# A change to a kernel

A Trainium2 kernel in raw Bass. Each change is traced through the code before it is run; then its result is given, and at the end why.

## The inputs

From the reference program:

~~~python
kernel_name = 'mk_flamingo_gated_d2_seqx_r4_0a4cf0'
~~~

The reference program's inputs, by name, type and shape:

~~~text
x: float32 [2, 1024, 256]
ctx_1024: float32 [2, 77, 256]
mask_BxS2_bf0: bool [2, 77]
g_xattn: float32 [2]
g_ffn: float32 [2]
L0_xattn_Wq: float32 [256, 256]
L0_xattn_bq: float32 [256]
L0_xattn_Wk: float32 [256, 256]
L0_xattn_bk: float32 [256]
L0_xattn_Wv: float32 [256, 256]
L0_xattn_bv: float32 [256]
L0_ffn_w_gate: float32 [768, 256]
L0_ffn_w_up: float32 [768, 256]
L0_ffn_w_down: float32 [256, 768]
L1_xattn_Wq: float32 [256, 256]
L1_xattn_bq: float32 [256]
L1_xattn_Wk: float32 [256, 256]
L1_xattn_bk: float32 [256]
L1_xattn_Wv: float32 [256, 256]
L1_xattn_bv: float32 [256]
L1_xattn_Wo: float32 [256, 256]
L1_xattn_bo: float32 [256]
L1_xattn_logit_scale: float32 [16]
L1_xattn_bias_table: float32 [257, 16]
L1_ffn_w_red: float32 [256, 16]
L1_ffn_wg: float32 [8, 16]
L1_ffn_W1: float32 [8, 256, 512]
L1_ffn_b1: float32 [8, 512]
L1_ffn_W2: float32 [8, 512, 256]
L1_ffn_b2: float32 [8, 256]
~~~

## The kernel

This version passes the check below. Parts that the changes do not touch are left out, as marked.

~~~python
import numpy as np
import concourse.bass as bass
from concourse import mybir
from contextlib import ExitStack
F32 = mybir.dt.float32
BF16 = mybir.dt.bfloat16
I16 = mybir.dt.int16
I32 = mybir.dt.int32
U8 = mybir.dt.uint8
ALU = mybir.AluOpType
ACT = mybir.ActivationFunctionType
AX = mybir.AxisListType
ds = bass.ds
P = 128
NB, S, D = 2, 1024, 256
NT = NB * S // P
TB = S // P
KEYS = 77
CH = D // P
H, HD = 16, 16
# ... lines 21 to 24 left out
VE = 2 * HD
F = 768
FJ = F // P
BLK = 32
QB = 512
NQB = NB * S // QB
HB = QB // 2
E, HID, G = 8, 512, 16
HJ = HID // P
NS = NT + E - 1
NP = NS // 2
# ... lines 36 to 43 stand in the diff
QMAX = 32767.0
# ... lines 45 to 50 stand in the diff
        self.ld_x = sem("ld_x")
        self.ld_x1 = sem("ld_x1")
# ... lines 53 to 56 left out
        self.ld_const = sem("ld_const")
        self.ld_w1 = sem("ld_w1")
# ... lines 59 to 65 stand in the diff
        self.ctxT_ps = sem("ctxT_ps")
        self.ctxT_sb = sem("ctxT_sb")
# ... lines 68 to 73 left out
        self.v0_ps = sem("v0_ps")
# ... lines 75 to 96 stand in the diff
        self.wstep_sb = sem("wstep_sb")
# ... lines 98 to 102 left out
        self.mv_a = sem("mv_a")
# ... lines 104 to 111 stand in the diff
        self.yT_ps = sem("yT_ps")
# ... lines 113 to 121 left out
        self.rstd_b = sem("rstd_b")
# ... lines 123 to 147 stand in the diff
        self.dn_ps = sem("dn_ps")
# ... lines 149 to 173 left out
        self.rstd_d = sem("rstd_d")
# ... lines 175 to 180 left out
        self.lx_sb = sem("lx_sb")
# ... lines 182 to 191 stand in the diff
        self.h_ps = sem("h_ps")
# ... lines 193 to 198 left out
        self.rows_out0 = sem("rows_out0")
        self.rows_out1 = sem("rows_out1")
# ... lines 201 to 204 left out
        self.pool_past = sem("pool_past")
class Chain:
    def __init__(self, eng, sem):
        self.eng, self.sem, self.base, self.n = eng, sem, 0, 0
# ... lines 209 to 212 left out
    def link(self, ins):
        self.eng.wait_ge(self.sem, self.mark(ins))
    def enter(self, i, per):
        self.done, self.per = self.base + self.n, per
        self.base, self.n = self.done + i * per, 0
    def leave(self, times):
        assert self.n == self.per, (self.n, self.per)
        self.base, self.n = self.done + times * self.per, 0
def flamingo_kernel(nc, a, out):
    ctx = ExitStack()
    with ctx:
        def sb(name, shape, dt=F32):
            return ctx.enter_context(nc.sbuf_tensor(name, shape, dt))
        def sem(name):
# ... lines 227 to 236 stand in the diff
        TMP = sb("tmp", [P, 6144])
# ... lines 238 to 240 left out
        def part(reg, off, shape, dt=F32):
            n = int(np.prod(shape[1:]))
            words = n if dt in (F32, I32) else n // 2
            v = reg[0:shape[0], off:off + words]
            if dt != F32:
                v = v.bitcast(dt)
            if len(shape) == 3:
                v = v.rearrange("p (a b) -> p a b", a=shape[1])
            if len(shape) == 4:
                v = v.rearrange("p (a b c) -> p a b c", a=shape[1], b=shape[2])
            return v
        ident = sb("ident", [P, P])
# ... lines 253 to 255 left out
        before = sb("before", [P, P], BF16)
        headof = sb("headof", [P, 8])
        expand = part(BIGU, 10880, [H, D])
# ... lines 259 to 269 stand in the diff
        CTX = part(BIGU, 8192, [KEYS, NB, D])
        WK0 = part(BIGU, 0, [P, CH, D])
# ... lines 272 to 302 left out
        amY = sb("amY", [P, NT])
        amG = sb("amG", [P, NQB * FJ])
        amU = sb("amU", [P, NQB * FJ])
        amZ = sb("amZ", [P, 2 * NQB])
        amP = sb("amP", [P, 2 * NQB])
        sc = sb("scalars", [P, 32])
# ... lines 309 to 314 left out
        WK1 = part(BIGU, 9280, [P, CH, D])
        WV1 = part(BIGU, 9792, [P, CH, D])
# ... lines 317 to 320 left out
        bv1 = part(BIGU, 10304, [1, D])
# ... lines 322 to 329 left out
        KBD = sb("k_blockdiag", [P, NB * CH * 8, KEYS])
        V1 = sb("v1", [KEYS, NB * H, VE])
# ... lines 332 to 350 left out
        WRT = part(BIGU, 11168, [G, D])
        wg = sb("wg", [E, G])
        wg2 = sb("wg2", [E, G])
        wgn = sb("wgn", [E, G])
        wss = sb("wss", [E, 3])
        WGNT = sb("wgnT", [G, E])
        GM = sb("gm", [P, CH, 32])
# ... lines 358 to 366 left out
        LM = sb("lm", [P, NT])
# ... lines 368 to 371 left out
        cnt_i = sb("cnt_i", [P, E], I32)
        tiles_e = sb("tiles_e", [P, E])
# ... lines 374 to 380 stand in the diff
        eslot = sb("eslot", [P, NS])
        EXPS = sb("exp_of_slot", [P, NS], I32)
        YW = YT[:, :, :].rearrange("p a b -> p (a b)")
        rb = [part(BIGG, 8192, [P, NP + 1, ROW]), part(BIGU, 8192, [P, NP, ROW])]
        ys = part(YW, 0, [P, 2, D])
        ysT = part(YW, 512, [P, 2, D])
        hb = part(YW, 1024, [P, 2, HID])
# ... lines 388 to 394 stand in the diff
            return t // TB * TB + (t - NEAR) % TB
# ... lines 396 to 400 left out
        def _(sp):
# ... lines 402 to 405 left out
            def row(v):
# ... lines 407 to 424 left out
            sp.dma_start(WK1, chunks(a["L1_xattn_Wk"])).then_inc(s.ld_l1, 16)
            sp.dma_start(WV1, chunks(a["L1_xattn_Wv"])).then_inc(s.ld_l1, 16)
# ... lines 427 to 430 left out
            sp.dma_start(bv1, row(a["L1_xattn_bv"])).then_inc(s.ld_l1, 16)
            sp.dma_start(bo1[:, :], row(a["L1_xattn_bo"]).to_broadcast([P, D])).then_inc(s.ld_l1, 16)
            sp.dma_start(ls[:, :], a["L1_xattn_logit_scale"].rearrange("(h a) -> h a", a=1)).then_inc(s.ld_l1, 16)
            mask = a["mask_BxS2_bf0"].rearrange("b k -> (b k)").rearrange("(a n) -> a n", a=1)
            sp.dma_start(keep8[:, :], mask.to_broadcast([P, NB * KEYS])).then_inc(s.ld_l1, 16)
            sp.dma_start(mrow8[:, :], mask).then_inc(s.ld_l1, 16)
            sp.dma_start(WR, chunks(a["L1_ffn_w_red"])).then_inc(s.ld_l1, 16)
# ... lines 438 to 446 stand in the diff
            sp.dma_start(CM[0:1, :, :], mask16).then_inc(s.ld_const, 16)
# ... lines 448 to 462 left out
                         a["L1_ffn_W2"].rearrange("e (c p) h -> p e c h", p=P)).then_inc(s.ld_w2, 16)
# ... lines 464 to 475 stand in the diff
            c.link(pool.memset(ident[:, :], 0.0))
            c.link(pool.memset(ones[:, :], 1.0))
            c.link(pool.affine_select(out=ident[:, :], in_=ident[:, :], compare_op=ALU.not_equal, fill=1.0,
                                      base=0, pattern=[[-1, P]], channel_multiplier=1))
            pool.tensor_copy(onesb[:, :], ones[:, :])
            c.link(pool.memset(flipb[:, :], 0.0))
            c.link(pool.affine_select(out=flipb[:, :], in_=flipb[:, :], compare_op=ALU.not_equal, fill=1.0,
                                      base=-(P - 1), pattern=[[1, P]], channel_multiplier=1))
# ... lines 484 to 487 left out
            c.link(pool.affine_select(out=headof[:, :], in_=ones[:, 0:8], compare_op=ALU.is_ge, fill=0.0,
                                      base=0, pattern=[[-HD, 8]], channel_multiplier=1))
            c.link(pool.affine_select(out=headof[:, :], in_=headof[:, :], compare_op=ALU.is_ge, fill=0.0,
                                      base=HD - 1, pattern=[[HD, 8]], channel_multiplier=-1))
            c.link(pool.memset(expand, 1.0))
            c.link(pool.affine_select(out=expand, in_=expand, compare_op=ALU.is_ge, fill=0.0,
                                      base=0, pattern=[[1, D]], channel_multiplier=-HD))
            c.link(pool.affine_select(out=expand, in_=expand, compare_op=ALU.is_ge, fill=0.0,
                                      base=HD - 1, pattern=[[-1, D]], channel_multiplier=HD))
            c.link(pool.affine_select(out=before[:, :], in_=onesb[:, :], compare_op=ALU.is_gt, fill=0.0,
                                      base=0, pattern=[[1, P]], channel_multiplier=-1))
# ... lines 499 to 512 stand in the diff
                c.link(pool.tensor_scalar(ve[:, :], mv[:, :, 1], EPS, None, ALU.add))
                pool.tensor_tensor(rstd[:, :], ve[:, :], mhalf[:, 0:4], ALU.pow).then_inc(done, 1)
            def rstds_of(a, b, ready, done, n):
                pool.wait_ge(ready, n)
                c.link(pool.tensor_scalar(ve4[:, a:b], mv4[:, a:b, 1], EPS, None, ALU.add))
                pool.tensor_tensor(rstd4[:, a:b], ve4[:, a:b], mhalf[:, a:b], ALU.pow).then_inc(done, 1)
            def quantised(n, part_):
                b = slice(48 * n, 48 * (n + 1))
                if part_ == 0:
# ... lines 522 to 524 left out
                    pool.tensor_tensor(WNI, WN[:, b, :], wrec[:, b].unsqueeze(2).to_broadcast([P, 48, BLK]),
                                       ALU.mult).then_inc(s.wsteps_sb, 1)
                else:
                    pool.wait_ge(s.wround_sb, n + 1)
                    (pool.tensor_tensor(WN[:, b, :], WNI, wscale[:, b].unsqueeze(2).to_broadcast([P, 48, BLK]),
                                              ALU.mult)).then_inc(s.wq_sb, 1)
            for b in range(NB):
                rstds_of(b * TB, (b + 1) * TB, s.mv_a, s.rstd_a, (b + 1) * TB)
            for g in range(NT // 4):
# ... lines 534 to 536 left out
                if g < 3:
# ... lines 538 to 548 stand in the diff
                pool.tensor_copy(mask16[:, b, :].rearrange("p (h k) -> p h k", h=H),
                                 mrow3[:, b, :].unsqueeze(1).to_broadcast([1, H, KEYS]))
# ... lines 551 to 559 left out
            c.link(pool.tensor_copy(ext[:, 0:MAXD - 1], tabT[:, 0:1].to_broadcast([H, MAXD - 1])))
# ... lines 561 to 567 stand in the diff
                for ci in range(CH):
                    n = (b * CH + ci) * 8
                    last = pool.tensor_tensor(KBD[:, n:n + 8, :],
# ... lines 571 to 579 stand in the diff
            c.leave(NT // 4)
            pool.wait_ge(s.wo_sb, 1)
            pool.wait_ge(s.y_c, NT)
            pool.tensor_tensor(X[:, :, 0:D], X[:, :, 0:D], bo1[:, :].unsqueeze(1).to_broadcast([P, NT, D]),
                               ALU.add).then_inc(s.bo_added, 1)
            for n in range(NEAR):
                pool.wait_ge(s.ld_near, 16 * (n + 1))
                for k in range(3):
                    ins = pool.tensor_copy(BN[:, 3 * n + k, :], bstage)
                    if k < 2:
                        c.link(ins)
                        c.link(pool.tensor_tensor(bstage, bstage, BN[:, 3 * n + k, :], ALU.subtract))
                ins.then_inc(s.near_sb, 1)
# ... lines 593 to 614 stand in the diff
        def _(act):
            c = Chain(act, s.act_step)
            def copy(out_, in_, ready, n, done, **k):
                act.wait_ge(ready, n)
                act.activation(out_, in_, ACT.Copy, **k).then_inc(done, 1)
            act.wait_ge(s.consts, 1)
            act.wait_ge(s.ld_l0, 16 * 9)
            act.activation(tg[:, :], gates[:, :], ACT.Tanh).then_inc(s.tg_sb, 1)
# ... lines 623 to 658 left out
            for g in range(3):
                copy(FW[:, (3 + g) * 512:(4 + g) * 512], pb[g], s.wT_ps, g + 1, s.wT_sb)
# ... lines 661 to 667 stand in the diff
                    copy(GT[:, j, ds(q * QB, QB)], pb[j], s.gu_ps, FJ * q + j + 1, s.gu_sb)
# ... lines 669 to 678 stand in the diff
            act.wait_ge(s.scal_g, 1)
            with act.Fori(0, NQB) as q:
                c.enter(q, 2)
                for h in range(2):
# ... lines 683 to 686 left out
                    act.activation(sig[:, h, :], ng[:, h, :], ACT.Sigmoid, scale=sc[:, 12:13]).then_inc(s.sig_done, 1)
# ... lines 688 to 754 left out
            for g in range(NT // 4 + 1):
# ... lines 756 to 760 left out
                if g:
                    if g > 2:
                        act.wait_ge(s.lg_ps, g - 2)
# ... lines 764 to 771 stand in the diff
                copy(ysT[:, u, :], pb[u][:, 0:D], s.ysT_ps, 2 * i + u + 1, s.ysT_sb)
            def gelu(u, i):
# ... lines 774 to 785 stand in the diff
                gelu(0, i)
                for u in nxt:
                    transposed(u, i + 1)
                if len(now) > 1:
# ... lines 790 to 796 stand in the diff
            step(NP, (0,), (), ())
        @block.vector
        def _(dve):
            c = Chain(dve, s.dve_step)
            def stats(tiles, ready, after=None):
                if after is not None:
                    dve.wait_ge(*after)
                    dve.sem_inc(s.dve_past, 1)
                marks = [c.mark(dve.bn_stats(stat[:, u, :], x)) for u, x in enumerate(tiles)]
                dve.wait_ge(s.dve_step, marks[3])
                dve.sem_inc(s.dve_past, 1)
                for u in range(4):
                    dve.bn_aggr(mv[:, u, :], stat[:, u, :]).then_inc(ready, 1)
# ... lines 810 to 828 left out
            def y_in(g):
                for t in range(4 * g, 4 * g + 4):
                    if g:
                        dve.wait_ge(s.yT_ps, t - 3)
                    dve.tensor_scalar(ya[:, t % 4, :], X[:, t, 0:D], mv4[:, t, 0:1], rstd4[:, t:t + 1],
                                      ALU.subtract, ALU.mult).then_inc(s.y_a, 1)
            def y2_in(g):
                dve.wait_ge(s.rstd_b, g + 1)
                for u in range(4):
                    if g:
                        dve.wait_ge(s.y2T_ps, 4 * g + u - 3)
                    normalise(u, y2a[:, u, :], X[:, 4 * g + u, 0:D]).then_inc(s.y_b, 1)
# ... lines 841 to 847 left out
            for ci in range(CH):
# ... lines 849 to 856 stand in the diff
            dve.wait_ge(s.ld_ffn, 16 * 3)
            for g in range(NT // 4):
# ... lines 859 to 871 left out
                for u in range(4):
                    x = X[:, 4 * g + u, 0:D]
                    dve.wait_ge(s.o0_ps, 4 * g + u + 1)
                    dve.scalar_tensor_tensor(x, pb[4 + u][:, 0:D], rden[:, u:u + 1], x,
                                             ALU.mult, ALU.add).then_inc(s.x1_done, 1)
# ... lines 877 to 880 left out
            def step_of(k, amax, unit):
# ... lines 882 to 884 left out
                else:
                    scalar(k, amax, ALU.mult, unit)
                    scalar(k, sc[:, k:k + 1], ALU.mult, 1.0 / QMAX, ALU.max, TINY)
# ... lines 888 to 895 stand in the diff
                dve.tensor_scalar(YT[:, :, q * QB:(q + 1) * QB], YT[:, :, q * QB:(q + 1) * QB], sc[:, 11:12], MAGIC,
                                  ALU.mult, ALU.add).then_inc(s.tq_y, 1)
            dve.wait_ge(s.els_sb, 1)
            dve.tensor_scalar(hscale[:, :], els[:, :], 4.0, HD ** -0.5, ALU.min, ALU.mult).then_inc(s.hsc_sb, 1)
            c.link(dve.tensor_tensor(wg2[:, :], wg[:, :], wg[:, :], ALU.mult))
            dve.tensor_reduce(wss[:, 0:1], wg2[:, :], AX.X, ALU.add).then_inc(s.wss_sb, 1)
# ... lines 902 to 904 left out
            dve.tensor_scalar(bo1[:, :], bo1[:, :], tg[:, 1:2], None, ALU.mult).then_inc(s.wo_sb, 1)
            with dve.Fori(0, NQB) as q:
                c.enter(q, FJ)
                for j in range(FJ):
                    dve.wait_ge(s.gu_sb, FJ + FJ * q + j + 1)
                    c.mark(dve.tensor_reduce(amG[:, ds(FJ * q + j, 1)], GT[:, j, ds(q * QB, QB)], AX.X, ALU.max,
# ... lines 911 to 920 stand in the diff
                                         bk1[:, ci:ci + 1], cscale[:, ci:ci + 1], ALU.add, ALU.mult))
            dve.tensor_tensor(K1T[:, :, :], K1T[:, :, :], keep.unsqueeze(1).to_broadcast([P, CH, NB * KEYS]),
                              ALU.mult).then_inc(s.k1_sb, 1)
            dve.wait_ge(s.wnorm_sb, 1)
# ... lines 925 to 931 stand in the diff
            def half(h):
# ... lines 933 to 937 left out
            def gated(q, h, mark):
                dve.wait_ge(s.dve_step, mark)
                dve.scalar_tensor_tensor(GT[:, half(h), ds(q * QB, QB)], sig[:, h, :].rearrange("p (j n) -> p j n", j=3),
                                         MAGIC / U16, ng[:, h, :].rearrange("p (j n) -> p j n", j=3),
                                         ALU.subtract, ALU.mult).then_inc(s.z_done, 1)
# ... lines 943 to 951 left out
            with dve.Fori(0, NQB) as q:
# ... lines 953 to 959 left out
                largest_up(q, 1)
# ... lines 961 to 973 stand in the diff
            with dve.Fori(0, NQB) as q:
                c.enter(q, 2)
                for h in range(2):
                    dve.wait_ge(s.nzu_done, 2 * q + h + 1)
                    dve.tensor_tensor(GT[:, half(h), ds(q * QB, QB)], nz[:, h, :].rearrange("p (j n) -> p j n", j=3),
                                      nu[:, h, :].rearrange("p (j n) -> p j n", j=3), ALU.mult).then_inc(s.p_done, 1)
                for h in range(2):
                    dve.wait_ge(s.p_done, 2 + 2 * q + h + 1)
                    c.mark(dve.tensor_reduce(amP[:, ds(2 * q + h, 1)], GT[:, half(h), ds(q * QB, QB)], AX.XY, ALU.max,
# ... lines 983 to 990 stand in the diff
                dve.tensor_scalar(b, b, sc[:, 20:21], MAGIC, ALU.mult, ALU.add).then_inc(s.tq_p, 1)
            scalar(21, sc[:, 19:20], ALU.mult, tg[:, 2:3])
            with dve.Fori(0, NT // 4) as i:
                c.enter(i, 4)
                t = 4 * i
                for u in range(4):
                    dve.wait_ge(s.dn_ps, t + u + 1)
                    dve.scalar_tensor_tensor(rows(t + u), pb[u][:, 0:D], sc[:, 21:22], rows(t + u),
                                             ALU.mult, ALU.add).then_inc(s.x2_done, 1)
# ... lines 1000 to 1054 left out
            def router_in(a, b):
                for p in range(a, b):
                    t = tile_at(p)
                    dve.wait_ge(s.rstd_d, 1 if p < TB else 2 if p < NT - NEAR else 3)
                    if p >= 4:
# ... lines 1060 to 1072 stand in the diff
            dve.tensor_copy(LGB[:, :, NEAR:TB, :], lg[:, :, 0:TB - NEAR, 0:E])
            c.link(dve.tensor_copy(LGB[:, :, 0:NEAR, :], lg[:, :, TB - NEAR:TB, 0:E]))
            c.link(dve.tensor_reduce(LM[:, :], LG, AX.X, ALU.max))
            LMB = LM[:, :].unsqueeze(2).to_broadcast([P, NT, E])
            dve.tensor_tensor(LX, LG, LMB, ALU.subtract).then_inc(s.lx_sb, 1)
# ... lines 1078 to 1081 left out
            dve.tensor_copy(OHB[:, :, :], OH).then_inc(s.oh_sb, 1)
# ... lines 1083 to 1089 stand in the diff
            c.link(dve.tensor_scalar(cnt_i[:, :], cnt_i[:, :], 7, None, ALU.arith_shift_right))
# ... lines 1091 to 1095 left out
            c.link(dve.tensor_tensor(CUM, pb[0][:, 0:NT * E].rearrange("p (t e) -> p t e", e=E),
# ... lines 1097 to 1108 stand in the diff
                e = dve.value_load(EXPS[0:1, ds(2 * i + u, 1)], min_val=0, max_val=E - 1)
                dve.wait_ge(s.h_ps, 2 * i + u + 1)
                dve.tensor_tensor(hb[:, u, :], pb[2 + u], B1[:, ds(e * HID, HID)], ALU.add).then_inc(s.hb_sb, 1)
# ... lines 1112 to 1114 left out
            def result(u, i, first=False):
                row = rb[u][:, ds(i, 1), :].rearrange("p a c -> p (a c)")
# ... lines 1117 to 1126 stand in the diff
                    bias1(u, i)
                for u in prev:
                    result(u, i - 1, first)
# ... lines 1130 to 1137 stand in the diff
            c.leave(1)
# ... lines 1139 to 1147 left out
        def _(pe):
            def mm(out_, lhsT, rhs, first, last):
                return pe.matmul(out_, lhsT=lhsT, rhs=rhs, start=first, stop=last)
# ... lines 1151 to 1162 left out
            def keysT(ps, w, done):
                for dj in range(CH):
                    for ci in range(CH):
                        ins = mm(ps[:, dj * NB * KEYS:(dj + 1) * NB * KEYS], w[:, ci, dj * P:(dj + 1) * P],
                                 CTXT[:, ci, :], ci == 0, ci == CH - 1)
                ins.then_inc(done, 1)
            def values(ps, w, bias, done):
                for b in range(NB):
                    for ci in range(CH):
                        mm(ps[0:KEYS, b * D:(b + 1) * D], CTXT[:, ci, b * KEYS:(b + 1) * KEYS], w[:, ci, :], ci == 0, False)
                    ins = mm(ps[0:KEYS, b * D:(b + 1) * D], ones[0:1, 0:KEYS], bias, False, True)
                ins.then_inc(done, 1)
# ... lines 1175 to 1237 left out
            def layer1_operands():
# ... lines 1239 to 1245 left out
                pe.wait_ge(s.pool_consts, 1)
# ... lines 1247 to 1265 stand in the diff
            for n, w in enumerate((WGT, WUT)):
# ... lines 1267 to 1417 left out
            for t in range(NT - 1):
                n = NT - 1 - t
# ... lines 1420 to 1426 stand in the diff
            W1f = W1.rearrange("p n h -> p (n h)")
# ... lines 1428 to 1487 left out
~~~

## The check

Each version is built for the chip and then run in the instruction-level simulator with its race detector on. The run must end, and the outputs must be finite and agree with the reference within bounds. A version can fail by a data race, a semaphore race, a deadlock, NaN or inf, wrong values, a read of memory that it has not written, or a refusal by the build. The simulator fills memory that was never written with NaN and refuses most reads of bytes that still belong to an earlier tile.

## Change 1, to the kernel above

~~~diff
--- before.py
+++ after.py
@@ -36,8 +36,9 @@
 MAXD = 128
 NEAR = 2
 EXT = NEAR * P + KEYS - 1
-ROW = D + 4
-NMR, RSTD, COEF, IDC = D, D + 1, D + 2, D + 3
+ROW = D + 2
+NMR, RSTD = D, D + 1
+KINDS = 5
 EPS = 1e-5
 MAGIC = 1.5 * 2.0 ** 23
 U16 = 2.0 ** 16
@@ -45,6 +46,10 @@
 TINY = 1e-12
 NEG = -(2.0 ** 126)
 NOWHERE = 1 << 20
+GATHERS = (1, 1, 2, 4, 7, 8)
+AHEAD = 8
+MX, MG, MZ, MU, MP = 1, 2, 3, 4, 5
+CSC, K1, V1S, WRT_, WGT_, GMS = 1, 2, 3, 4, 5, 6
 class Signals:
     def __init__(self, sem):
         self.ld_l0 = sem("ld_l0")
@@ -59,7 +64,6 @@
         self.ld_w2 = sem("ld_w2")
         self.ld_b1 = sem("ld_b1")
         self.ld_b2 = sem("ld_b2")
-        self.pads_written = sem("pads_written")
         self.ext_stored = sem("ext_stored")
         self.consts = sem("consts")
         self.pool_consts = sem("pool_consts")
@@ -75,22 +79,17 @@
         self.v0_sb = sem("v0_sb")
         self.els_sb = sem("els_sb")
         self.hsc_sb = sem("hsc_sb")
-        self.csc_ps = sem("csc_ps")
-        self.k1_ps = sem("k1_ps")
+        self.l1_ps = sem("l1_ps")
         self.csc_sb = sem("csc_sb")
         self.k1_sb = sem("k1_sb")
-        self.v1_ps = sem("v1_ps")
         self.v1_sb = sem("v1_sb")
         self.kbd_sb = sem("kbd_sb")
         self.ext_sb = sem("ext_sb")
-        self.wrT_ps = sem("wrT_ps")
         self.wrT_sb = sem("wrT_sb")
         self.wss_sb = sem("wss_sb")
         self.wnorm_sb = sem("wnorm_sb")
         self.wgn_sb = sem("wgn_sb")
-        self.wgT_ps = sem("wgT_ps")
         self.wgT_sb = sem("wgT_sb")
-        self.gm_ps = sem("gm_ps")
         self.gm_sb = sem("gm_sb")
         self.tg_sb = sem("tg_sb")
         self.wo_sb = sem("wo_sb")
@@ -104,8 +103,6 @@
         self.rstd_a = sem("rstd_a")
         self.keep_sb = sem("keep_sb")
         self.slots_sb = sem("slots_sb")
-        self.am_u = sem("am_u")
-        self.ar_u = sem("ar_u")
         self.wn_sb = sem("wn_sb")
         self.scal_u = sem("scal_u")
         self.y_a = sem("y_a")
@@ -123,25 +120,19 @@
         self.y_b = sem("y_b")
         self.y2T_ps = sem("y2T_ps")
         self.y2T_sb = sem("y2T_sb")
-        self.ax_sb = sem("ax_sb")
-        self.ar_x = sem("ar_x")
+        self.am_sb = sem("am_sb")
+        self.ar_sb = sem("ar_sb")
         self.scal_x = sem("scal_x")
         self.tq_y = sem("tq_y")
         self.nq = sem("nq")
         self.gu_ps = sem("gu_ps")
         self.gu_sb = sem("gu_sb")
-        self.am_g = sem("am_g")
-        self.ar_g = sem("ar_g")
         self.scal_g = sem("scal_g")
         self.sig_done = sem("sig_done")
         self.z_done = sem("z_done")
-        self.am_z = sem("am_z")
-        self.ar_z = sem("ar_z")
         self.scal_z = sem("scal_z")
         self.nzu_done = sem("nzu_done")
         self.p_done = sem("p_done")
-        self.am_p = sem("am_p")
-        self.ar_p = sem("ar_p")
         self.scal_p = sem("scal_p")
         self.tq_p = sem("tq_p")
         self.no_done = sem("no_done")
@@ -182,10 +173,17 @@
         self.ex_sb = sem("ex_sb")
         self.oh_sb = sem("oh_sb")
         self.cnt_ps = sem("cnt_ps")
-        self.pos_sb = sem("pos_sb")
-        self.scattered = sem("scattered")
-        self.rows_in = sem("rows_in")
-        self.more_rows_in = sem("more_rows_in")
+        self.ln_row = sem("ln_row")
+        self.row_stored0 = sem("row_stored0")
+        self.row_stored1 = sem("row_stored1")
+        self.row_stored2 = sem("row_stored2")
+        self.coef_sb = sem("coef_sb")
+        self.vals_sb = sem("vals_sb")
+        self.place_sb = sem("place_sb")
+        self.at_row_sb = sem("at_row_sb")
+        self.owner_ps = sem("owner_ps")
+        self.owner_sb = sem("owner_sb")
+        self.gathered = [sem(f"gathered{n}") for n in range(len(GATHERS))]
         self.ys_sb = sem("ys_sb")
         self.ysT_ps = sem("ysT_ps")
         self.ysT_sb = sem("ysT_sb")
@@ -227,10 +225,9 @@
             return ctx.enter_context(nc.semaphore(name))
         bank = [ctx.enter_context(nc.psum_tensor(f"bank{i}", [P, 512], F32)) for i in range(8)]
         pb = [b[:, :] for b in bank]
-        rows_d = nc.dram_tensor("sorted_rows", [NS * P, ROW], F32).ap()
+        rows_d = nc.dram_tensor("token_rows", [NT * P, ROW], F32).ap()
         ext_d = nc.dram_tensor("bias_by_distance", [H, EXT], F32).ap()
         X = sb("x_rows", [P, NT, ROW])
-        XI = X[:, :, :].bitcast(I32)
         YT = sb("yT", [P, CH, NB * S])
         BIGG = sb("big_g", [P, FJ * NB * S])
         BIGU = sb("big_u", [P, FJ * NB * S])
@@ -259,11 +256,17 @@
         mhalf = sb("mhalf", [P, NT])
         half = sb("half", [E, 1])
         warm = sb("warm", [1, 1])
-        ids = sb("ids", [P, NT], I32)
+        lane_i = part(BIGG, 4608, [P, P], I32)
+        lane = sb("lane", [P, P], BF16)
+        turn_i = part(BIGG, 4864, [P, NT], I32)
+        self_i = part(BIGG, 4896, [P, NT], I32)
+        vals = sb("vals", [P, NT, KINDS], BF16)
+        rest = sb("rest", [P, NT])
         earlier = sb("earlier", [P, E, E])
-        slot_i = part(BIGG, 4608, [P, NS, E - 1], I32)
+        slot_i = part(BIGG, 4928, [P, NS, E - 1], I32)
         slot = sb("slot", [P, NS, E - 1])
-        rank_i = part(BIGG, 4800, [P, E], I32)
+        nth = sb("nth", [P, NS])
+        rank_i = part(BIGG, 5120, [P, E], I32)
         rank = sb("rank", [P, E])
         gates = sb("gates", [P, 4])
         tg = sb("tg", [P, 4])
@@ -374,7 +377,20 @@
         start_e = sb("start_e", [P, E])
         start128 = sb("start128", [P, E])
         pos_i = sb("pos_i", [P, NT], I32)
-        rid = sb("row_ids", [P, 2], I32)
+        rem_i = sb("rem_i", [P, NT], I32)
+        rem = sb("rem", [P, NT], BF16)
+        quo = sb("quo", [P, NT])
+        coef = sb("coef", [P, NT])
+        IN_SLOT = part(BIGU, 8832, [P, NT, NS])
+        PLACE = part(BIGU, 9216, [P, NT, KINDS * NS], BF16)
+        AT_ROW = part(BIGU, 10240, [P, NT, P], BF16)
+        KW = KBD[:, :, :].rearrange("p n k -> p (n k)")
+        owner = part(KW, 0, [P, KINDS, NS])
+        tok = part(KW, 128, [P, NS])
+        gone = part(KW, 160, [P, NS])
+        gid = part(KW, 192, [P, NS], I32)
+        sid = part(KW, 224, [P, NS], I32)
+        coef_s = part(KW, 256, [P, NS])
         mv4 = sb("mv4", [P, NT, 2])
         ve4 = sb("ve4", [P, NT])
         rstd4 = sb("rstd4", [P, NT])
@@ -388,7 +404,6 @@
         hT = part(YW, 2048, [P, 2, HID])
         res = part(YW, 3072, [P, 2, D])
         ob = part(YW, 3584, [P, 2, D])
-        pad = part(BIGG, 4864, [P, ROW])
         NPB = TB // 2
         FAR = NPB - NEAR // 2
         def position(t):
@@ -438,9 +453,6 @@
             sp.dma_start(wg[:, :], a["L1_ffn_wg"]).then_inc(s.ld_l1, 16)
             sp.dma_start(tab0[:, :], a["L1_xattn_bias_table"][0:1, :]).then_inc(s.ld_l1, 16)
             sp.dma_start(tabT, a["L1_xattn_bias_table"].rearrange("r h -> h r"), allow_slow_non_contiguous=True).then_inc(s.ld_ext, 16)
-            sp.wait_ge(s.pool_consts, 1)
-            sp.dma_start(rows_d.rearrange("(t p) c -> p t c", p=P),
-                         pad.unsqueeze(1).to_broadcast([P, NS, ROW])).then_inc(s.pads_written, 16)
             sp.wait_ge(s.ext_sb, 1)
             sp.dma_start(ext_d, ext).then_inc(s.ext_stored, 16)
             sp.wait_ge(s.const_sb, 1)
@@ -464,12 +476,12 @@
             sp.dma_start(B1, row(a["L1_ffn_b1"].rearrange("e h -> (e h)")).to_broadcast([P, E * HID])).then_inc(s.ld_b1, 16)
             sp.wait_ge(s.x3_done, NT)
             sp.dma_start(B2, row(a["L1_ffn_b2"].rearrange("e h -> (e h)")).to_broadcast([P, E * D])).then_inc(s.ld_b2, 16)
-            sp.wait_ge(s.scattered, 16 * NT)
             rows_t = rows_d.rearrange("(t p) c -> p t c", p=P)
-            for u in range(2):
-                sp.dma_start(rb[u][:, 0, :], rows_t[:, u, :]).then_inc(s.rows_in, 16)
-            for u in range(2):
-                sp.dma_start(rb[u][:, 1:, :], rows_t[:, 2 + u::2, :]).then_inc(s.more_rows_in, 16)
+            sp.wait_ge(s.ln_row, 1)
+            sp.dma_start(rows_t[:, 0:TB, :], X[:, 0:TB, :]).then_inc(s.row_stored0, 16)
+            sp.dma_start(rows_t[:, TB + NEAR:NT, :], X[:, TB + NEAR:NT, :]).then_inc(s.row_stored1, 16)
+            sp.wait_ge(s.ln_row, 2)
+            sp.dma_start(rows_t[:, TB:TB + NEAR, :], X[:, TB:TB + NEAR, :]).then_inc(s.row_stored2, 16)
         @block.gpsimd
         def _(pool):
             c = Chain(pool, s.pool_step)
@@ -499,14 +511,17 @@
             c.link(pool.affine_select(out=earlier[:, :, :], in_=ones[:, 0:E * E].rearrange("p (a b) -> p a b", a=E),
                                       compare_op=ALU.is_gt, fill=0.0, base=0, pattern=[[1, E], [-1, E]],
                                       channel_multiplier=0))
-            c.link(pool.iota(ids[:, :], pattern=[[P, NT]], base=0, channel_multiplier=1))
+            c.link(pool.iota(lane_i, pattern=[[1, P]], base=0, channel_multiplier=0))
+            c.link(pool.iota(turn_i, pattern=[[1, NT]], base=1, channel_multiplier=0))
+            c.link(pool.iota(self_i, pattern=[[0, NT]], base=0, channel_multiplier=1))
             c.link(pool.iota(slot_i, pattern=[[1, NS], [0, E - 1]], base=0, channel_multiplier=0))
             c.link(pool.iota(rank_i, pattern=[[-1, E]], base=E, channel_multiplier=0))
             pool.tensor_copy(slot[:, :, :], slot_i)
-            pool.tensor_copy(rank[:, :], rank_i)
-            c.link(pool.memset(pad, 0.0))
-            pool.iota(pad[:, IDC:IDC + 1].bitcast(I32), pattern=[[0, 1]], base=NOWHERE,
-                      channel_multiplier=0).then_inc(s.pool_consts, 1)
+            pool.tensor_copy(nth[:, :], slot_i[:, :, 0])
+            pool.tensor_copy(lane[:, :], lane_i)
+            pool.tensor_copy(vals[:, :, 0], turn_i)
+            pool.tensor_copy(vals[:, :, 1], self_i)
+            pool.tensor_copy(rank[:, :], rank_i).then_inc(s.pool_consts, 1)
             def rstds(t, mv_ready, done, per):
                 pool.wait_ge(mv_ready, t + 4)
                 pool.sem_inc(s.pool_past, 1)
@@ -538,11 +553,12 @@
                     quantised(g, 0)
             pool.wait_ge(s.ld_l1, 16 * 14)
             pool.tensor_scalar(keep, keep8[:, :], -1.0, 1.0, ALU.mult, ALU.add).then_inc(s.keep_sb, 1)
-            def all_max(k, ready, done):
-                pool.wait_ge(ready, 1)
+            def all_max(n):
+                pool.wait_ge(s.am_sb, n)
+                k = 2 * (n - 1)
                 pool.partition_all_reduce(sc[:, k + 1:k + 2], sc[:, k:k + 1], P,
-                                          bass.bass_isa.ReduceOp.max).then_inc(done, 1)
-            all_max(0, s.ax_sb, s.ar_x)
+                                          bass.bass_isa.ReduceOp.max).then_inc(s.ar_sb, 1)
+            all_max(MX)
             c.link(pool.tensor_scalar(mrow, mrow8[:, :], NEG, None, ALU.mult))
             mrow3 = mrow.rearrange("p (b k) -> p b k", b=NB)
             for b in range(NB):
@@ -561,7 +577,7 @@
             pool.tensor_copy(ext[:, MAXD - 1:EXT], tabT[:, 0:EXT - MAXD + 1]).then_inc(s.ext_sb, 1)
             pool.wait_ge(s.wss_sb, 1)
             pool.tensor_tensor(wss[:, 1:2], wss[:, 0:1], half[:, :], ALU.pow).then_inc(s.wnorm_sb, 1)
-            all_max(2, s.am_g, s.ar_g)
+            all_max(MG)
             pool.wait_ge(s.k1_sb, 1)
             K1B = K1T[:, :, :].rearrange("p c (b k) -> p c b k", b=NB)
             for b in range(NB):
@@ -571,9 +587,9 @@
                                               K1B[:, ci, b, :].unsqueeze(1).to_broadcast([P, 8, KEYS]),
                                               headof[:, :].unsqueeze(2).to_broadcast([P, 8, KEYS]), ALU.mult)
             last.then_inc(s.kbd_sb, 1)
-            all_max(4, s.am_z, s.ar_z)
-            all_max(6, s.am_u, s.ar_u)
-            all_max(8, s.am_p, s.ar_p)
+            all_max(MZ)
+            all_max(MU)
+            all_max(MP)
             with pool.Fori(0, NT // 4) as i:
                 c.enter(i, 1)
                 rstds(4 * i, s.mv_c, s.rstd_c, 1)
@@ -593,22 +609,32 @@
             rstds_of(0, TB, s.mv_d, s.rstd_d, TB)
             rstds_of(TB + NEAR, NT, s.mv_d, s.rstd_d, NT - NEAR)
             rstds_of(TB, TB + NEAR, s.mv_d, s.rstd_d, NT)
-            pool.wait_ge(s.pads_written, 16)
-            pool.wait_ge(s.pos_sb, 1)
-            for t in range(NT):
-                pool.indirect_dma_start(rows_d, bass.IndirectOffsetOnAxis(pos_i[:, t:t + 1], 0),
-                                        X[:, t, :], None).then_inc(s.scattered, 16)
-            def rows_out(u, t):
+            pool.wait_ge(s.coef_sb, 1)
+            c.link(pool.tensor_copy(vals[:, :, 2], coef[:, :]))
+            c.link(pool.tensor_tensor(rest[:, :], coef[:, :], vals[:, :, 2], ALU.subtract))
+            c.link(pool.tensor_copy(vals[:, :, 3], rest[:, :]))
+            c.link(pool.tensor_tensor(rest[:, :], rest[:, :], vals[:, :, 3], ALU.subtract))
+            pool.tensor_copy(vals[:, :, 4], rest[:, :]).then_inc(s.vals_sb, 1)
+            chunk = [n for n, k in enumerate(GATHERS) for _ in range(k)]
+            def gather(t):
+                pool.indirect_dma_start(rb[t % 2][:, t // 2, :], None, rows_d,
+                                        bass.IndirectOffsetOnAxis(gid[:, t:t + 1], 0)).then_inc(s.gathered[chunk[t]], 16)
+            def rows_out(t):
                 pool.wait_ge(s.res_sb, 2 + t + 1)
-                pool.sem_inc(s.pool_past, 1)
                 pool.indirect_dma_start(out.rearrange("b s d -> (b s) d"),
-                                        bass.IndirectOffsetOnAxis(rid[:, u:u + 1], 0),
-                                        res[:, u, :], None, bounds_check=NB * S - 1,
-                                        oob_is_err=False).then_inc(s.rows_out0 if u == 0 else s.rows_out1, 16)
-            with pool.Fori(0, NS // 2) as i:
-                rows_out(0, 2 * i)
-                rows_out(1, 2 * i + 1)
-            rows_out(0, NS - 1)
+                                        bass.IndirectOffsetOnAxis(sid[:, t:t + 1], 0),
+                                        res[:, t % 2, :], None, bounds_check=NB * S - 1,
+                                        oob_is_err=False).then_inc(s.rows_out0 if t % 2 == 0 else s.rows_out1, 16)
+            pool.wait_ge(s.row_stored0, 16)
+            pool.wait_ge(s.row_stored1, 16)
+            pool.wait_ge(s.row_stored2, 16)
+            pool.wait_ge(s.owner_sb, 1)
+            for t in range(AHEAD):
+                gather(t)
+            for t in range(NS):
+                rows_out(t)
+                if t + AHEAD < NS:
+                    gather(t + AHEAD)
             pool.wait_ge(s.rows_out0, 16 * (NS // 2 + 1))
             pool.wait_ge(s.rows_out1, 16 * (NS // 2))
         @block.scalar
@@ -661,7 +687,7 @@
             for q in range(NQB):
                 copy(YT[:, :, q * QB:(q + 1) * QB], YT[:, :, q * QB:(q + 1) * QB], s.tq_y, q + 1, s.nq, bias=-MAGIC)
             act.sem_inc(s.gu_sb, FJ)
-            act.wait_ge(s.pads_written, 16)
+            act.wait_ge(s.pool_consts, 1)
             act.wait_ge(s.wq_sb, 3)
             with act.Fori(0, NQB) as q:
                 for j in range(FJ):
@@ -669,10 +695,10 @@
             for g in range(6):
                 w = g if g < 3 else g + 3
                 copy(FW[:, w * 512:(w + 1) * 512], pb[(2, 3, 4)[g % 3]], s.wT_ps, 3 + g + 1, s.wT_sb)
-            copy(V1[:, :, 0:HD], pb[7][0:KEYS, :].rearrange("p (n d) -> p n d", d=HD), s.v1_ps, 1, s.v1_sb)
-            copy(WRT, pb[0][0:G, 0:D], s.wrT_ps, 1, s.wrT_sb)
-            copy(WGNT[:, :], pb[0][0:G, D:D + E], s.wgT_ps, 1, s.wgT_sb)
-            copy(GM[:, :, 0:E], pb[1][:, 0:CH * E].rearrange("p (c e) -> p c e", c=CH), s.gm_ps, 1, s.gm_sb)
+            copy(V1[:, :, 0:HD], pb[7][0:KEYS, :].rearrange("p (n d) -> p n d", d=HD), s.l1_ps, V1S, s.v1_sb)
+            copy(WRT, pb[0][0:G, 0:D], s.l1_ps, WRT_, s.wrT_sb)
+            copy(WGNT[:, :], pb[0][0:G, D:D + E], s.l1_ps, WGT_, s.wgT_sb)
+            copy(GM[:, :, 0:E], pb[1][:, 0:CH * E].rearrange("p (c e) -> p c e", c=CH), s.l1_ps, GMS, s.gm_sb)
             act.activation(warm[:, :], warm[:, :], ACT.Sigmoid)
             act.wait_ge(s.ld_const, 16 * 7)
             act.wait_ge(s.ext_stored, 16)
@@ -764,8 +790,12 @@
                     copy(lT[:, (g - 1) % 2, :], pb[4 + (g - 1) % 2][:, 0:P], s.lT_ps, g, s.lT_sb)
             act.wait_ge(s.lx_sb, 1)
             act.activation(LX, LX, ACT.Exp).then_inc(s.ex_sb, 1)
+            firsts = [sum(GATHERS[:n]) for n in range(len(GATHERS))]
             def normalised(u, i):
-                row = rb[u][:, ds(i, 1), :].rearrange("p a c -> p (a c)")
+                if 2 * i + u in firsts:
+                    n = firsts.index(2 * i + u)
+                    act.wait_ge(s.gathered[n], 16 * GATHERS[n])
+                row = rb[u][:, i, :]
                 act.activation(ys[:, u, :], row[:, 0:D], ACT.Identity, scale=row[:, RSTD:RSTD + 1],
                                bias=row[:, NMR:NMR + 1]).then_inc(s.ys_sb, 1)
             def transposed(u, i):
@@ -774,12 +804,10 @@
                 act.wait_ge(s.hb_sb, 2 * i + u + 1)
                 act.activation(hb[:, u, :], hb[:, u, :], ACT.Gelu).then_inc(s.gelu_sb, 1)
             act.activation(warm[:, :], warm[:, :], ACT.Gelu)
-            act.wait_ge(s.rows_in, 16 * 2)
             for u in range(2):
                 normalised(u, 0)
             for u in range(2):
                 transposed(u, 0)
-            act.wait_ge(s.more_rows_in, 16 * 2)
             for u in range(2):
                 normalised(u, 1)
             def step(i, now, nxt, nxt2):
@@ -790,7 +818,7 @@
                     gelu(1, i)
                 for u in nxt2:
                     normalised(u, i + 2)
-            with act.Fori(0, NP - 2) as i:
+            for i in range(NP - 2):
                 step(i, (0, 1), (0, 1), (0, 1))
             step(NP - 2, (0, 1), (0, 1), (0,))
             step(NP - 1, (0, 1), (0,), ())
@@ -849,8 +877,6 @@
                 ins = dve.tensor_scalar(K0T[:, ci, :], pb[2][:, ci * NB * KEYS:(ci + 1) * NB * KEYS],
                                         bk0[:, ci:ci + 1], D ** -0.5, ALU.add, ALU.mult)
             ins.then_inc(s.k0_sb, 1)
-            dve.wait_ge(s.pool_consts, 1)
-            dve.tensor_copy(XI[:, :, IDC], ids[:, :])
             dve.wait_ge(s.rstd_a, 1)
             y_in(0)
             moments0(1)
@@ -888,8 +914,8 @@
                     c.link(dve.reciprocal(sc[:, k + 1:k + 2], sc[:, k:k + 1]))
                     scalar(k + 1, sc[:, k + 1:k + 2], ALU.mult, unit)
             dve.wait_ge(s.dve_step, c.base + c.n)
-            dve.tensor_reduce(sc[:, 0:1], amY[:, :], AX.X, ALU.max).then_inc(s.ax_sb, 1)
-            dve.wait_ge(s.ar_x, 1)
+            dve.tensor_reduce(sc[:, 0:1], amY[:, :], AX.X, ALU.max).then_inc(s.am_sb, 1)
+            dve.wait_ge(s.ar_sb, MX)
             step_of(10, sc[:, 1:2], None)
             dve.wait_ge(s.y2T_sb, NT)
             for q in range(NQB):
@@ -911,10 +937,10 @@
                                              apply_absolute_value=True))
             c.leave(NQB)
             dve.wait_ge(s.dve_step, c.base)
-            dve.tensor_reduce(sc[:, 2:3], amG[:, :], AX.X, ALU.max).then_inc(s.am_g, 1)
-            dve.wait_ge(s.csc_ps, 1)
+            dve.tensor_reduce(sc[:, 2:3], amG[:, :], AX.X, ALU.max).then_inc(s.am_sb, 1)
+            dve.wait_ge(s.l1_ps, CSC)
             c.link(dve.tensor_copy(cscale[:, :], pb[5][:, 0:CH]))
-            dve.wait_ge(s.k1_ps, 1)
+            dve.wait_ge(s.l1_ps, K1)
             dve.wait_ge(s.keep_sb, 1)
             for ci in range(CH):
                 c.link(dve.tensor_scalar(K1T[:, ci, :], pb[6][:, ci * NB * KEYS:(ci + 1) * NB * KEYS],
@@ -925,7 +951,7 @@
             c.link(dve.tensor_scalar(wss[:, 1:2], wss[:, 1:2], 1e-4, None, ALU.max))
             c.link(dve.reciprocal(wss[:, 2:3], wss[:, 1:2]))
             dve.tensor_scalar(wgn[:, :], wg[:, :], wss[:, 2:3], None, ALU.mult).then_inc(s.wgn_sb, 1)
-            dve.wait_ge(s.ar_g, 1)
+            dve.wait_ge(s.ar_sb, MG)
             step_of(12, sc[:, 3:4], sc[:, 10:11])
             dve.sem_inc(s.z_done, 2)
             dve.sem_inc(s.scal_g, 1)
@@ -961,13 +987,13 @@
                 largest_gated(q, 1)
             c.leave(NQB)
             dve.wait_ge(s.dve_step, c.base)
-            dve.tensor_reduce(sc[:, 4:5], amZ[:, :], AX.X, ALU.max).then_inc(s.am_z, 1)
-            dve.tensor_reduce(sc[:, 6:7], amU[:, :], AX.X, ALU.max).then_inc(s.am_u, 1)
-            dve.wait_ge(s.ar_z, 1)
+            dve.tensor_reduce(sc[:, 4:5], amZ[:, :], AX.X, ALU.max).then_inc(s.am_sb, 1)
+            dve.tensor_reduce(sc[:, 6:7], amU[:, :], AX.X, ALU.max).then_inc(s.am_sb, 1)
+            dve.wait_ge(s.ar_sb, MZ)
             dve.sem_inc(s.p_done, 2)
             step_of(14, sc[:, 5:6], sc[:, 12:13])
             dve.sem_inc(s.scal_z, 1)
-            dve.wait_ge(s.ar_u, 1)
+            dve.wait_ge(s.ar_sb, MU)
             step_of(16, sc[:, 7:8], sc[:, 10:11])
             dve.sem_inc(s.scal_u, 1)
             scalar(18, sc[:, 14:15], ALU.mult, sc[:, 16:17])
@@ -983,8 +1009,8 @@
                                              apply_absolute_value=True))
             c.leave(NQB)
             dve.wait_ge(s.dve_step, c.base)
-            dve.tensor_reduce(sc[:, 8:9], amP[:, :], AX.X, ALU.max).then_inc(s.am_p, 1)
-            dve.wait_ge(s.ar_p, 1)
+            dve.tensor_reduce(sc[:, 8:9], amP[:, :], AX.X, ALU.max).then_inc(s.am_sb, 1)
+            dve.wait_ge(s.ar_sb, MP)
             step_of(19, sc[:, 9:10], sc[:, 18:19])
             with dve.Fori(0, 2 * NQB) as q:
                 b = GT[:, :, ds(q * HB, HB)]
@@ -1060,13 +1086,21 @@
                         dve.wait_ge(s.y4T_ps, p - 3)
                     dve.tensor_scalar(y4[:, p % 4, :], X[:, t, 0:D], mv4[:, t, 0:1], rstd4[:, t:t + 1],
                                       ALU.subtract, ALU.mult).then_inc(s.y_d, 1)
+            def ln_rows(a, b):
+                dve.tensor_copy(X[:, a:b, RSTD], rstd4[:, a:b])
+                return dve.scalar_tensor_tensor(X[:, a:b, NMR], mv4[:, a:b, 0], -1.0, rstd4[:, a:b],
+                                                ALU.mult, ALU.mult)
             dve.wait_ge(s.near_sb, NEAR)
             router_in(0, 4)
             residual(NT - 2, (NB - 1) * TB, 1)
             moments(NT - 2, (NB - 1) * TB)
-            router_in(4, NT)
-            dve.tensor_copy(X[:, :, RSTD], rstd4[:, :])
-            dve.scalar_tensor_tensor(X[:, :, NMR], mv4[:, :, 0], -1.0, rstd4[:, :], ALU.mult, ALU.mult)
+            dve.wait_ge(s.rstd_d, 2)
+            ln_rows(0, TB)
+            ln_rows(TB + NEAR, NT).then_inc(s.ln_row, 1)
+            router_in(4, NT - NEAR)
+            dve.wait_ge(s.rstd_d, 3)
+            ln_rows(TB, TB + NEAR).then_inc(s.ln_row, 1)
+            router_in(NT - NEAR, NT)
             dve.wait_ge(s.lg_ps, NT // 4)
             lg = pb[6][:, 0:NT * 32].rearrange("p (b t e) -> p b t e", b=NB, t=TB)
             LGB = LG.rearrange("p (b t) e -> p b t e", b=NB)
@@ -1083,7 +1117,7 @@
             dve.wait_ge(s.ex_sb, 1)
             c.link(dve.tensor_reduce(LM[:, :], LX, AX.X, ALU.add))
             c.link(dve.reciprocal(LM[:, :], LM[:, :]))
-            dve.tensor_scalar(X[:, :, COEF], LM[:, :], tg[:, 3:4], None, ALU.mult)
+            dve.tensor_scalar(coef[:, :], LM[:, :], tg[:, 3:4], None, ALU.mult).then_inc(s.coef_sb, 1)
             dve.wait_ge(s.cnt_ps, 1)
             c.link(dve.tensor_reduce(tot[:, :], pb[1][:, 0:NT * E].rearrange("p (t e) -> p e t", e=E), AX.X, ALU.add))
             c.link(dve.tensor_scalar(cnt_i[:, :], tot[:, :], float(P - 1), None, ALU.add))
@@ -1097,12 +1131,35 @@
                                      start128[:, :].unsqueeze(1).to_broadcast([P, NT, E]), ALU.add))
             c.link(dve.tensor_tensor(CUM, CUM, OH, ALU.mult))
             c.link(dve.tensor_reduce(LM[:, :], CUM, AX.X, ALU.add))
-            dve.tensor_copy(pos_i[:, :], LM[:, :]).then_inc(s.pos_sb, 1)
+            c.link(dve.tensor_copy(pos_i[:, :], LM[:, :]))
+            c.link(dve.tensor_scalar(rem_i[:, :], pos_i[:, :], P - 1, None, ALU.bitwise_and))
+            c.link(dve.tensor_scalar(pos_i[:, :], pos_i[:, :], 7, None, ALU.arith_shift_right))
+            c.link(dve.tensor_copy(rem[:, :], rem_i[:, :]))
+            c.link(dve.tensor_copy(quo[:, :], pos_i[:, :]))
+            c.link(dve.tensor_tensor(IN_SLOT, nth[:, :].unsqueeze(1).to_broadcast([P, NT, NS]),
+                                     quo[:, :].unsqueeze(2).to_broadcast([P, NT, NS]), ALU.is_equal))
+            dve.wait_ge(s.vals_sb, 1)
+            dve.tensor_tensor(PLACE.rearrange("p t (k n) -> p t k n", k=KINDS),
+                              IN_SLOT.unsqueeze(2).to_broadcast([P, NT, KINDS, NS]),
+                              vals[:, :, :].unsqueeze(3).to_broadcast([P, NT, KINDS, NS]),
+                              ALU.mult).then_inc(s.place_sb, 1)
+            for g in range(NT // 4):
+                dve.tensor_tensor(AT_ROW[:, 4 * g:4 * g + 4, :], lane[:, :].unsqueeze(1).to_broadcast([P, 4, P]),
+                                  rem[:, 4 * g:4 * g + 4].unsqueeze(2).to_broadcast([P, 4, P]),
+                                  ALU.is_equal).then_inc(s.at_row_sb, 1)
             c.link(dve.tensor_tensor(slot[:, :, :], slot[:, :, :],
                                      start_e[:, 1:E].unsqueeze(1).to_broadcast([P, NS, E - 1]), ALU.is_ge))
             c.link(dve.tensor_reduce(eslot[:, :], slot[:, :, :], AX.X, ALU.add))
             dve.tensor_copy(EXPS[:, :], eslot[:, :]).then_inc(s.slots_sb, 1)
             dve.wait_ge(s.slots_sb, 1)
+            dve.wait_ge(s.owner_ps, 1)
+            c.link(dve.tensor_copy(owner, pb[7][:, 0:KINDS * NS].rearrange("p (k n) -> p k n", k=KINDS)))
+            c.link(dve.scalar_tensor_tensor(tok, owner[:, 0, :], float(P), owner[:, 1, :], ALU.mult, ALU.add))
+            dve.tensor_scalar(gid, tok, -float(P), 0.0, ALU.add, ALU.max)
+            c.link(dve.tensor_scalar(gone, tok, 0.0, float(NOWHERE), ALU.is_equal, ALU.mult))
+            dve.scalar_tensor_tensor(sid, tok, -float(P), gone, ALU.add, ALU.add).then_inc(s.owner_sb, 1)
+            c.link(dve.tensor_tensor(coef_s, owner[:, 2, :], owner[:, 3, :], ALU.add))
+            c.link(dve.tensor_tensor(coef_s, coef_s, owner[:, 4, :], ALU.add))
             dve.wait_ge(s.ld_b1, 16)
             dve.wait_ge(s.ld_b2, 16)
             def bias1(u, i):
@@ -1117,10 +1174,9 @@
                 e = dve.value_load(EXPS[0:1, ds(2 * i + u, 1)], min_val=0, max_val=E - 1)
                 if not first:
                     dve.wait_ge(s.rows_out0 if u == 0 else s.rows_out1, 16 * i)
-                dve.tensor_copy(rid[:, u:u + 1], row[:, IDC:IDC + 1].bitcast(I32))
                 dve.wait_ge(s.eo_ps, 2 * i + u + 1)
                 c.link(dve.tensor_tensor(ob[:, u, :], pb[6 + u][:, 0:D], B2[:, ds(e * D, D)], ALU.add))
-                dve.scalar_tensor_tensor(res[:, u, :], ob[:, u, :], row[:, COEF:COEF + 1], row[:, 0:D],
+                dve.scalar_tensor_tensor(res[:, u, :], ob[:, u, :], coef_s[:, ds(2 * i + u, 1)], row[:, 0:D],
                                          ALU.mult, ALU.add).then_inc(s.res_sb, 1)
             def step(i, now, prev, first=False):
                 for u in now:
@@ -1130,8 +1186,6 @@
                 for u in now:
                     hidden(u, i)
             dve.sem_inc(s.res_sb, 2)
-            dve.wait_ge(s.rows_in, 16 * 2)
-            dve.wait_ge(s.more_rows_in, 16 * 2)
             step(0, (0, 1), ())
             c.enter(0, 2)
             step(1, (0, 1), (0, 1), True)
@@ -1247,19 +1301,19 @@
                 pe.wait_ge(s.hsc_sb, 1)
                 for ci in range(CH):
                     ins = mm(pb[5][:, ci:ci + 1], expand[:, ci * P:(ci + 1) * P], hscale[:, :], True, True)
-                ins.then_inc(s.csc_ps, 1)
-                keysT(pb[6], WK1, s.k1_ps)
-                values(pb[7], WV1, bv1, s.v1_ps)
+                ins.then_inc(s.l1_ps, 1)
+                keysT(pb[6], WK1, s.l1_ps)
+                values(pb[7], WV1, bv1, s.l1_ps)
                 for ci in range(CH):
                     ins = pe.transpose(pb[0][0:G, ci * P:(ci + 1) * P], WR[:, ci, :], ident[:, :])
-                ins.then_inc(s.wrT_ps, 1)
+                ins.then_inc(s.l1_ps, 1)
                 pe.wait_ge(s.wgn_sb, 1)
                 pe.wait_ge(s.wrT_sb, 1)
-                pe.transpose(pb[0][0:G, D:D + E], wgn[:, :], ident[0:E, 0:E]).then_inc(s.wgT_ps, 1)
+                pe.transpose(pb[0][0:G, D:D + E], wgn[:, :], ident[0:E, 0:E]).then_inc(s.l1_ps, 1)
                 pe.wait_ge(s.wgT_sb, 1)
                 for ci in range(CH):
                     ins = mm(pb[1][:, ci * E:(ci + 1) * E], WRT[:, ci * P:(ci + 1) * P], WGNT[:, :], True, True)
-                ins.then_inc(s.gm_ps, 1)
+                ins.then_inc(s.l1_ps, 1)
                 pe.wait_ge(s.gm_sb, 1)
                 pe.wait_ge(s.k1_sb, 1)
                 pe.wait_ge(s.wT_sb, 9)
@@ -1420,7 +1474,11 @@
                 ins = mm(pb[0][:, (t + 1) * E:NT * E].rearrange("p (t e) -> p t e", e=E), onesb[:, :],
                          OHB[:, t:t + 1, :].to_broadcast([P, n, E]), False, t == NT - 2)
             ins.then_inc(s.cnt_ps, 1)
-            pe.wait_ge(s.pos_sb, 1)
+            pe.wait_ge(s.place_sb, 1)
+            for t in range(NT):
+                pe.wait_ge(s.at_row_sb, t // 4 + 1)
+                ins = mm(pb[7][:, 0:KINDS * NS], AT_ROW[:, t, :], PLACE[:, t, :], t == 0, t == NT - 1)
+            ins.then_inc(s.owner_ps, 1)
             pe.wait_ge(s.slots_sb, 1)
             pe.wait_ge(s.ld_w1, 16)
             pe.wait_ge(s.ld_w2, 16)
~~~

### Trace

1. The diff, in order.
- Constants: `ROW` 260 to 258, `KINDS=5`, `GATHERS`, `AHEAD=8`, and indices for shared semaphores.
- Signals: five `l1_ps`-type semaphores merge into `l1_ps`. The am_*/ar_* pairs merge into `am_sb`/`ar_sb`. `pads_written`, `pos_sb`, `scattered` and `rows_in` go. `ln_row`, `row_stored0..2`, `coef_sb`, `vals_sb`, `place_sb`, `at_row_sb`, `owner_ps`, `owner_sb` and `gathered[0..5]` arrive.
- Buffers: iota scratch in `BIGG` 4608 to 5128; `IN_SLOT`, `PLACE`, `AT_ROW` in `BIGU`; `owner`, `tok`, `gid`, `sid`, `coef_s` over `KBD`.
- SP: the pad store and sorted loads go; three token-row stores arrive.
- Pool: iotas, the `coef` split, gathers and output scatters, with the output loop unrolled.
- ACT: `pool_consts` replaces `pads_written`; `normalised` waits on gather chunks; the loop is unrolled.
- DVE: `ln_rows`, placement one-hots, owner decoding, `coef_s`.
- PE: `l1_ps`, and 16 matmuls into `pb[7]`.

2. Merged semaphores. Do the numbers follow increment order? PE increments `l1_ps` after cscale, keysT, values, WR transpose, wgn transpose, GM: 1 to 6, matching CSC, K1, V1S, WRT_, WGT_, GMS. All are one engine, and matmuls complete in program order. `all_max(n)` uses `k = 2 * (n - 1)`: 0, 2, 4, 6, 8, the same columns as before. DVE increments `am_sb` in the order X, G, Z, U, P, and Pool calls follow that order. Closed.

3. Removed waits. DVE no longer waits on `pool_consts`, but its next line is `dve.wait_ge(s.rstd_a, 1)`, and Pool increments that after the constants. ACT, before overwriting `GT`, waits on `pool_consts`, carried by the `rank` copy, the last of the scratch readers on Pool. Across Q7 cores, completion of one instruction requires every core to finish it, and each core takes its instructions in sequence, so the earlier copies are done. Closed.

4. Layout. `lane_i` ends at 4736, `turn_i` 4880, `self_i` 4912, `slot_i` 4928+161=5089, `rank_i` 5128. No mutual overlap. `IN_SLOT` is 16*23=368 words, ending at 9200; `PLACE` is 1840 bf16 = 920 words, ending at 10136; `AT_ROW` is 1024 words, ending at 11264 of 12288. `rb[1]` spans 8192 to 11030 and overlaps all three. Can a gather overwrite them early? Pool waits on `owner_sb`; that follows `owner_ps`, which follows the last PE read, which follows `place_sb` after the `IN_SLOT` read. Closed. In `KW`, owner takes 115 of 128 words, and the other views take 23 within spacing of at least 32. The other tenants of `BIGU` in that phase are in left-out lines.

5. Placement values. `turn` is t+1 ≤ 16, `self` ≤ 127 and `lane` ≤ 127, all exact in bf16. The coefficient is split in three bf16 parts. For token (t,p), `tok = 128*(t+1)+p`, so `gid = 128*t+p`, matching `rows_t`. An empty row gives tok 0: gid 0, a written DRAM row; sid = 1048576-128, beyond bounds and skipped under `oob_is_err=False`. `PLACE` has three free dimensions, which the 3-D layout of tensor_tensor carries. The PE output has 115 columns, inside bank 7, with `start` only at t=0. Closed.

6. Row stores. `ln_rows(0, TB)` and `ln_rows(TB + NEAR, NT)` precede `ln_row` 1; `ln_rows(TB, TB + NEAR)` precedes `ln_row` 2. SP waits for 1 and then 2. Each store has its own semaphore, and Pool waits for 16 on all three before gathering, which covers DRAM write-then-read as the Trainium skill's page "DMA: Bandwidth & Descriptors" demands (a full completion count). Closed.

7. PSUM bank 7 reuse. The owner copy from `pb[7]` precedes any `hb_sb` on DVE. Expert output into `pb[6 + u]` depends on gelu, which depends on `hb_sb`. Closed.

8. Gather chunks. `GATHERS` sums to 1+1+2+4+7+8=23=NS. `firsts` = 0, 1, 2, 4, 8, 15. Chunk 4 holds tiles 8 to 14; chunk 5 holds tiles 15 to 22. Each tile adds 16, so totals 112 and 128 are unambiguous as full-chunk waits. The first two trips on ACT: the prologue normalises tiles 0, 1, 2, 3. `step(0)` runs gelu of 0, 1 and normalises 4, 5 (chunk 3, wait 64). `step(1)` runs gelu of 2, 3 and normalises 6, 7. Tiles 0 to 7 are all issued by `for t in range(AHEAD): gather(t)`. No block so far.

9. Middle trip: can chunk 4 be complete when ACT asks? ACT `step(2)`: `gelu(0, i)`, transposes of tiles 6 and 7, gelu of tile 5, then `normalised(u, i + 2)` with u=0 is tile 8. It is in `firsts` with n=4, so ACT executes `act.wait_ge(s.gathered[4], 16 * 7)`, i.e. 112. That needs gathers 8, 9, ..., 14.

10. Who issues gather 14? Pool: `rows_out(t)` then `gather(t + AHEAD)`, so gather 14 comes after `rows_out(6)`. That begins `pool.wait_ge(s.res_sb, 2 + t + 1)`, i.e. 9. `res_sb` starts from `dve.sem_inc(s.res_sb, 2)`, so 9 needs seven results, tiles 0 to 6. `result` for tile 6 waits `eo_ps` ≥ 7.

11. Can tile 6 finish without ACT? Its hidden row passes through `act.activation(hb[:, u, :], hb[:, u, :], ACT.Gelu)` with u=0, i=3, which ACT issues only in `step(3)`. ACT is still inside `step(2)` at the chunk wait, and its instruction stream is in order. Could DVE supply the result early? Each result waits for expert output, which is built from the gelu'd activations. PE could not legitimately count tile 6 without `gelu_sb` for it; the exact PE wait is left out, but the data flow needs it.

12. Maximum reachable state: gelu done for tiles 0 to 5, so results 0 to 5 and `res_sb` = 8. Pool completes `rows_out(5)`, issues `gather(13)` and stops at `rows_out(6)`. `gathered[4]` has tiles 8 to 13, 6*16=96, below 112. ACT waits for 112, Pool waits for `res_sb` 9, DVE waits for expert output 7, and PE waits for gelu of tile 6. This is a closed cycle that no timing changes.

13. Output side, briefly. DVE before rewriting `res` waits `16 * i` on the per-parity semaphore, with one scatter per tile: first needed at i=1, 16. Row reads in `result` come after `eo_ps`, hence after the gather. `coef_s` is linked before use. No other fault.

14. Weighing. Addresses, counts and PSUM reuse close where printed. The one fault is certain on every schedule: the seven-tile chunk needs a gather issued only after a result which lies behind the waiting ACT instruction. No earlier printed fault intervenes. The forecast is a hang in the expert phase, at ACT's wait for `gathered[4]`.

Verdict before the run: it deadlocks (chance of passing: 3 in 100).

### Result

The version deadlocked.

~~~text
DeadlockException: Deadlock detected!
simulate(): machine quiescent with 21 timeline(s) still parked — deadlock:
  core 0 I-1353: parked on SemWait { wait: SyncWait { sync_type: semaphore, id: 235, ant_name: Some("gathered4"), wait_mode: sem_ge_imm, wait_value: Some(112), wait_reg: None }, receive_overhead_ns: 8 }
  core 0 I-358: parked on SemWait { wait: SyncWait { sync_type: semaphore, id: 246, ant_name: Some("res_sb"), wait_mode: sem_ge_imm, wait_value: Some(7), wait_reg: None }, receive_overhead_ns: 8 }
[cut]
~~~

## Trying a fix

Steps 9 to 11 found this cycle: ACT's `gathered4` wait for 112 is there. Pool's `res_sb` wait of 7 is `rows_out(4)`, so only gathers 8 to 11 count: 64. A repair must issue chunk 4 without ACT's progress; `AHEAD = 15` covers five chunks.

~~~diff
--- before.py
+++ after.py
@@ -48,5 +48,5 @@
 NOWHERE = 1 << 20
 GATHERS = (1, 1, 2, 4, 7, 8)
-AHEAD = 8
+AHEAD = 15
 MX, MG, MZ, MU, MP = 1, 2, 3, 4, 5
 CSC, K1, V1S, WRT_, WGT_, GMS = 1, 2, 3, 4, 5, 6
~~~

Gathers 0 to 14 now precede `rows_out(0)`, so the wait for 112 depends on no result. Chunk 5's gather 22 follows `rows_out(7)`; when ACT asks at tile 15, the stalled run's pattern, shifted three steps, gives results 0 to 9. Each tile has its own place in `rb`, so early gathers overwrite no row. The risk is an unseen tenant there, or a race that the deadlock hid; both look small. Chance of passing: 85 in 100.

The patched version passed the check.

The run confirms that no wait stays unmet and that the hidden parts agree in values; it was not run on a chip. The patch cures the fault. It gives up the interleaving of gathers 8 to 14 with output scatters.

"must issue chunk 4 without ACT's progress" is too strong: results that are certain before ACT's wait may count, and smaller chunks in `GATHERS` could also mend it. Shrinking chunk 4 alone would not be enough with `AHEAD = 8`, because chunk 5 needs gather 22, which then follows `rows_out(14)`, and result 14 needs a gelu that ACT issues only in `step(7)`, after its wait at tile 15 in `step(5)`. Naming Pool's `rows_out(4)` and "gives results 0 to 9" are inferences; the second rests on left-out PE lines.

## Why change 1 failed

The rule that decides this comes from the code: each engine's stream is in order, so a wait must not need a gather that is issued only after work behind that wait.

Before the change, SP loaded all the sorted rows, and no load waited for a result, so ACT's `more_rows_in` wait could always end.

A chip would hang too, since the same semaphore cycle is in the program (not run there).

The trace in hindsight. The forecast was right. Steps 8 to 11 decided it, with the right semaphore, value and cycle.

Step 12 is false in its final state. "results 0 to 5 and `res_sb` = 8" should be results 0 to 3 and 6, as the parked wait for 7 shows. "stops at `rows_out(6)`" should be `rows_out(4)`, and "Pool waits for `res_sb` 9" should be 7. "6*16=96" should be at most 4·16 = 64, from gathers 8 to 11. Its stated waits for DVE and PE rested on left-out lines, and expert output 7 cannot be DVE's wait while result 4 is missing.

Step 1 is false in "five `l1_ps`-type semaphores merge": six do.

Step 13's "No other fault" and step 14's "The one fault" are false as well: with `AHEAD = 8`, the wait for chunk 5 forms a second cycle of the same kind, which the first one kept ACT from reaching. `AHEAD = 15` removes both.

The deadlock alone left the layout and placement checks of steps 4 and 5 open; the patched version's pass agrees with them.

To carry over. When completions are grouped into chunks behind one wait, find the chunk's last member and check that its issue does not depend on work that the waiting engine does later; at the chunk's first use, the issue-ahead distance and the results already certain by then must together cover the whole chunk.
